# Warm-up matmuls on the tensor engine at the start of the fused attention, mixing and expert kernel, with their operand buffer and semaphore

A Trainium2 kernel in raw Bass, reviewed for correctness before it was run.

## The reference

~~~python
import numpy as np
import jax
import jax.numpy as jnp
def _softmax(x, axis=-1):
    return jax.nn.softmax(x, axis=axis)
def _gelu(x):
    return jax.nn.gelu(x, approximate=True)
def _silu(x):
    return jax.nn.silu(x)
def _sigmoid(x):
    return jax.nn.sigmoid(x)
def _layernorm(x, axis=-1, eps=1e-05):
    m = jnp.mean(x, axis=axis, keepdims=True)
    v = jnp.var(x, axis=axis, keepdims=True)
    return (x - m) / jnp.sqrt(v + eps)
def _scatter_add(tgt, idx, src, axis=0):
    return tgt.at[idx].add(src)
def _segment_sum(src, seg, n):
    return jax.ops.segment_sum(src, seg, n)
kernel_name = 'mk_perceiver_d1_seqx_r2_d69334'
def setup_inputs(seed: int=0):
    np.random.seed(seed)
    _w = jnp.asarray
    def _rec_inputs():
        import jax
        import jax.numpy as jnp
        _rk = jax.random.key(seed)
        x = -0.0002928 + 1 * jax.random.normal(jax.random.fold_in(_rk, 1), (32, 32, 512), jnp.float32)
        _lenS = 32 - jax.random.randint(jax.random.fold_in(_rk, 7), (32,), 0, max(1, 32 // 4) + 1, jnp.int32)
        _lenS2 = 257 - jax.random.randint(jax.random.fold_in(_rk, 8), (32,), 0, max(1, 257 // 4) + 1, jnp.int32)
        _ctx_1024P = jax.random.normal(jax.random.fold_in(_rk, 11), (32, 16, 512), jnp.float32)
        _ctx_1024c = jax.random.dirichlet(jax.random.fold_in(_rk, 511), 0.3 * jnp.ones((16,), jnp.float32), (32, 257))
        _ctx_1024t = jnp.einsum('bsk,bkd->bsd', _ctx_1024c, _ctx_1024P)
        _ctx_1024t = _ctx_1024t * jax.lax.rsqrt(jnp.mean(jnp.square(_ctx_1024t)) + 1e-12) * 0.953939
        ctx_1024 = -1.39393e-06 + 0.999914 * (_ctx_1024t + 0.3 * jax.random.normal(jax.random.fold_in(_rk, 611), (32, 257, 512), jnp.float32))
        _validS = jnp.arange(32)[None, :] < _lenS[:, None]
        _validS2 = jnp.arange(257)[None, :] < _lenS2[:, None]
        _causal = jnp.tril(jnp.ones((32, 32), dtype=bool))
        mask_1x1xSxS2_ik0 = jnp.where(jnp.broadcast_to(_validS2[0:1, None, None, :], (1, 1, 32, 257)), 0, 1).astype(jnp.int32)
        return (x, ctx_1024, mask_1x1xSxS2_ik0)
    x, ctx_1024, mask_1x1xSxS2_ik0 = _rec_inputs()
    def _L0_xattn_setup():
        import jax, jax.numpy as jnp
        import numpy as np
        B, S, D, H = (2, 1024, 512, 16)
        DK = D // H
        key = jax.random.key(seed)
        ks = jax.random.split(key, 12)
        std = 1.0 / np.sqrt(D)
        inp = {'query': jax.random.normal(ks[0], (B, S, D), jnp.float32), 'key': jax.random.normal(ks[1], (B, S, D), jnp.float32), 'value': jax.random.normal(ks[2], (B, S, D), jnp.float32), 'mask': jnp.tril(jnp.ones((S, S), jnp.int32))[None, None, :, :], 'Wq': jax.random.normal(ks[3], (D, D), jnp.float32) * std, 'bq': jax.random.normal(ks[4], (D,), jnp.float32) * std, 'Wk': jax.random.normal(ks[5], (D, D), jnp.float32) * std, 'bk': jax.random.normal(ks[6], (D,), jnp.float32) * std, 'Wv': jax.random.normal(ks[7], (D, D), jnp.float32) * std, 'bv': jax.random.normal(ks[8], (D,), jnp.float32) * std, 'Wo': jax.random.normal(ks[9], (D, D), jnp.float32) * std, 'bo': jax.random.normal(ks[10], (D,), jnp.float32) * std}
        return inp
    _L0_xattn_all = _L0_xattn_setup()
    _L0_xattn_in = {k: v for k, v in _L0_xattn_all.items() if k in ('Wq', 'bq', 'Wk', 'bk', 'Wv', 'bv', 'Wo', 'bo')}
    del _L0_xattn_all
    def _L0_attn_setup():
        import jax, jax.numpy as jnp
        import numpy as np
        D = 512
        def _bind(a, b):
            return jnp.fft.irfft(jnp.fft.rfft(a, axis=-1) * jnp.fft.rfft(b, axis=-1), n=a.shape[-1], axis=-1)
        def _unbind(s, q):
            return jnp.fft.irfft(jnp.fft.rfft(s, axis=-1) * jnp.conj(jnp.fft.rfft(q, axis=-1)), n=q.shape[-1], axis=-1)
        key = jax.random.key(seed)
        ks = jax.random.split(key, 7)
        scale = 1.0 / np.sqrt(D)
        x = jax.random.normal(ks[0], (4, 2048, D), dtype=jnp.float32)
        Wq = jax.random.normal(ks[1], (D, D), dtype=jnp.float32) * scale
        Wk = jax.random.normal(ks[2], (D, D), dtype=jnp.float32) * scale
        Wv = jax.random.normal(ks[3], (D, D), dtype=jnp.float32) * scale
        bq = jnp.zeros((D,), jnp.float32)
        bk = jnp.zeros((D,), jnp.float32)
        bv = jnp.zeros((D,), jnp.float32)
        return {'x': x, 'Wq': Wq, 'bq': bq, 'Wk': Wk, 'bk': bk, 'Wv': Wv, 'bv': bv}
    _L0_attn_all = _L0_attn_setup()
    _L0_attn_in = {k: v for k, v in _L0_attn_all.items() if k in ('Wq', 'bq', 'Wk', 'bk', 'Wv', 'bv')}
    del _L0_attn_all
    def _L0_ffn_setup():
        import jax, jax.numpy as jnp
        import numpy as np
        D = 512
        H = 2048
        E = 8
        B, N = (2, 1024)
        key = jax.random.key(seed)
        ks = jax.random.split(key, 5)
        x = jax.random.normal(ks[0], (B, N, D), dtype=jnp.float32)
        W1 = jax.random.normal(ks[1], (E, D, H), dtype=jnp.float32) / np.sqrt(D)
        W2 = jax.random.normal(ks[2], (E, H, D), dtype=jnp.float32) / np.sqrt(H)
        Wg = jax.random.normal(ks[3], (D, E), dtype=jnp.float32) / np.sqrt(D)
        bg = jax.random.normal(ks[4], (E,), dtype=jnp.float32) * 0.01
        return {'x': x, 'W1': W1, 'W2': W2, 'Wg': Wg, 'bg': bg}
    _L0_ffn_all = _L0_ffn_setup()
    _L0_ffn_in = {k: v for k, v in _L0_ffn_all.items() if k in ('W1', 'W2', 'Wg', 'bg')}
    del _L0_ffn_all
    return {'x': x, 'ctx_1024': ctx_1024, 'mask_1x1xSxS2_ik0': mask_1x1xSxS2_ik0, 'L0_xattn_Wq': _L0_xattn_in['Wq'], 'L0_xattn_bq': _L0_xattn_in['bq'], 'L0_xattn_Wk': _L0_xattn_in['Wk'], 'L0_xattn_bk': _L0_xattn_in['bk'], 'L0_xattn_Wv': _L0_xattn_in['Wv'], 'L0_xattn_bv': _L0_xattn_in['bv'], 'L0_xattn_Wo': _L0_xattn_in['Wo'], 'L0_xattn_bo': _L0_xattn_in['bo'], 'L0_attn_Wq': _L0_attn_in['Wq'], 'L0_attn_bq': _L0_attn_in['bq'], 'L0_attn_Wk': _L0_attn_in['Wk'], 'L0_attn_bk': _L0_attn_in['bk'], 'L0_attn_Wv': _L0_attn_in['Wv'], 'L0_attn_bv': _L0_attn_in['bv'], 'L0_ffn_W1': _L0_ffn_in['W1'], 'L0_ffn_W2': _L0_ffn_in['W2'], 'L0_ffn_Wg': _L0_ffn_in['Wg'], 'L0_ffn_bg': _L0_ffn_in['bg']}
def reference(x, ctx_1024, mask_1x1xSxS2_ik0, L0_xattn_Wq, L0_xattn_bq, L0_xattn_Wk, L0_xattn_bk, L0_xattn_Wv, L0_xattn_bv, L0_xattn_Wo, L0_xattn_bo, L0_attn_Wq, L0_attn_bq, L0_attn_Wk, L0_attn_bk, L0_attn_Wv, L0_attn_bv, L0_ffn_W1, L0_ffn_W2, L0_ffn_Wg, L0_ffn_bg):
    import jax
    import jax.numpy as jnp
    def _L0_xattn_ref(query, key, value, mask, Wq, bq, Wk, bk, Wv, bv, Wo, bo):
        import jax, jax.numpy as jnp
        import numpy as np
        B, S, D, H = (2, 1024, 512, 16)
        DK = D // H
        b = query.shape[0]
        Q = query @ Wq.T + bq
        K = key @ Wk.T + bk
        V = value @ Wv.T + bv
        Q = Q.reshape(b, -1, H, DK).transpose(0, 2, 1, 3)
        K = K.reshape(b, -1, H, DK).transpose(0, 2, 1, 3)
        V = V.reshape(b, -1, H, DK).transpose(0, 2, 1, 3)
        scores = jnp.einsum('bhqd,bhkd->bhqk', Q, K) / jnp.sqrt(jnp.float32(DK))
        scores = jnp.where(mask == 0, -jnp.inf, scores)
        weights = jax.nn.softmax(scores, axis=-1)
        attn = jnp.einsum('bhqk,bhkd->bhqd', weights, V)
        attn = attn.transpose(0, 2, 1, 3).reshape(b, -1, D)
        return attn @ Wo.T + bo
    def _L0_attn_ref(x, Wq, bq, Wk, bk, Wv, bv):
        import jax, jax.numpy as jnp
        import numpy as np
        D = 512
        def _bind(a, b):
            return jnp.fft.irfft(jnp.fft.rfft(a, axis=-1) * jnp.fft.rfft(b, axis=-1), n=a.shape[-1], axis=-1)
        def _unbind(s, q):
            return jnp.fft.irfft(jnp.fft.rfft(s, axis=-1) * jnp.conj(jnp.fft.rfft(q, axis=-1)), n=q.shape[-1], axis=-1)
        q = jnp.einsum('bsd,de->bse', x, Wq) + bq
        k = jnp.einsum('bsd,de->bse', x, Wk) + bk
        v = jnp.einsum('bsd,de->bse', x, Wv) + bv
        x_k = _bind(k, v)
        s = jnp.sum(x_k, axis=1, keepdims=True)
        out = _unbind(s, q)
        return out
    def _L0_ffn_ref(x, W1, W2, Wg, bg):
        import jax, jax.numpy as jnp
        import numpy as np
        D = 512
        H = 2048
        E = 8
        B, N = (2, 1024)
        b, n, d = x.shape
        e = Wg.shape[1]
        xf = x.reshape(b * n, d)
        logits = xf @ Wg + bg
        one_hot = jax.nn.one_hot(jnp.argmax(logits, axis=-1), e, dtype=x.dtype)
        h = jax.nn.gelu(jnp.einsum('td,edh->eth', xf, W1), approximate=True)
        y = jnp.einsum('eth,ehd->etd', h, W2)
        out = jnp.einsum('etd,te->td', y, one_hot)
        return out.reshape(b, n, d)
    x = x + _L0_xattn_ref(_layernorm(x, axis=-1), ctx_1024, ctx_1024, mask_1x1xSxS2_ik0, L0_xattn_Wq, L0_xattn_bq, L0_xattn_Wk, L0_xattn_bk, L0_xattn_Wv, L0_xattn_bv, L0_xattn_Wo, L0_xattn_bo)
    x = x + _L0_attn_ref(_layernorm(x, axis=-1), L0_attn_Wq, L0_attn_bq, L0_attn_Wk, L0_attn_bk, L0_attn_Wv, L0_attn_bv)
    x = x + _L0_ffn_ref(_layernorm(x, axis=-1), L0_ffn_W1, L0_ffn_W2, L0_ffn_Wg, L0_ffn_bg)
    return x
_drawn_inputs = setup_inputs
def setup_inputs(seed=0):
    import zlib
    import numpy as np
    out = dict(_drawn_inputs(seed))
    spreads = {'L0_attn_bq': (0.0, 0.1), 'L0_attn_bk': (0.0, 0.1), 'L0_attn_bv': (0.0, 0.1)}
    factors = {'L0_xattn_bk': 64.0,
     'L0_ffn_W1': 57.772,
     'L0_ffn_W2': 48.014,
     'L0_ffn_Wg': 51.044,
     'L0_ffn_bg': 64.0}
    for name, (base, spread) in spreads.items():
        noise = np.random.default_rng([zlib.crc32(name.encode()), seed]).standard_normal(out[name].shape)
        drawn = base * np.exp(spread * noise) if base else spread * noise
        out[name] = jnp.asarray(drawn.astype(out[name].dtype))
    for name, factor in factors.items():
        out[name] = (out[name] * factor).astype(out[name].dtype)
    return out
~~~

## The kernel before

This version passed the check below.

Parts that the change does not touch are left out, as marked.

~~~python
from contextlib import ExitStack
from itertools import count
import concourse.bass as bass
from concourse import mybir
F32 = mybir.dt.float32
F16 = mybir.dt.float16
I32 = mybir.dt.int32
U32 = mybir.dt.uint32
ALU = mybir.AluOpType
ACT = mybir.ActivationFunctionType
AX_X = mybir.AxisListType.X
P = 128
B, S, D = 32, 32, 512
L = 257
H = 16
DK = D // H
KC = D // P
HC = P // DK
T = B * S
NT = T // P
PB = 2
STEPS = B // PB
EARLY_STEPS = 8
BIAS_TILES = {2: (0, 1), 4: (2, 3), 6: (4, 5), 7: (6, 7)}
LAST_ROWS = 4 * PB * (D // P)
LM = 256
PAIRS = PB * KC
P_BLOCKS = 2 * KC * LM // P + 1
E, FF = 8, 2048
FC = FF // P
CAP = 160
CB = CAP - P
ROUNDS = -(-T // CAP)
PIECES = 8
NF = D // 2
HT = NT // 2
EPS = 1e-5
SX = 2.0 ** 8
SW = 2.0 ** 12
SK = 2.0 ** 6
SP_ = 2.0 ** 12
SF = 2.0 ** 8
SG = 2.0 ** 6
S2 = 2.0 ** 7
SH = 2.0 ** 3
NEG = -1e30
ISD = 1.0 / (float(DK) ** 0.5)
def perceiver_block(nc, i, out):
    ctx = ExitStack()
    with ctx:
        def sem(name):
            return ctx.enter_context(nc.semaphore(name))
        KB = 1024
        arena = ctx.enter_context(nc.sbuf_tensor("arena", [P, 204 * KB // 4], F32))
        banks = [ctx.enter_context(nc.psum_tensor(f"bank{n}", [P, 512], F32)) for n in range(8)]
        BA, BB, BC, BD, BE, BF, BG, BH = banks
        PROJ_BANKS = (BA, BB, BE)
        SCORE_BANKS = (BC, BD, BF, BH)
        HALF = P // 2
        TR_BANKS = (BE, BF, BG, BH)
        FOLD_BANKS = (BC, BA, BD, BB)
        H_BANKS = (BA, BB, BE, BF)
        FIRST_BANKS = (BG, BH, BA, BB)
# ... lines 64 to 137 left out
        wo_off = xa.at
        wo = [xa.take([KC, D], F16) for _ in range(2)]
        attT = [xa.take([KC, T], F16) for _ in range(2)]
        lnT = attT
        stage_off = xa.at
        ctx_stage = [xa.take([KC, PB * LM], F32) for _ in range(2)]
        ctx_all = xa.take([4, KC, PB * LM], F16)
        ctx_hl = [[ctx_all[:, 2 * n + z] for z in range(2)] for n in range(2)]
        wq = ctx_hl[1]
        kT_off = xa.at
        kT = [xa.take([KC, PB, L + 1], F16) for _ in range(2)]
        v_hl = [xa.take([PB * 2, D], F16) for _ in range(2)]
        q_bd = [xa.take([KC, PB, HALF], F16) for _ in range(2)]
        sm_off = xa.at
        sm = xa.take([PAIRS, L], F32)
        p_off = xa.at
        p_rows = [xa.take([P_BLOCKS * P], F16) for _ in range(PB)]
        p_hl = [[z[:, n * KC * LM:(n + 1) * KC * LM].rearrange("p (c x) -> p c x", c=KC) for z in p_rows] for n in range(2)]
        p_last = [z[:, 2 * KC * LM:2 * KC * LM + LAST_ROWS].rearrange("p (r n j) -> p r n j", r=2, n=2) for z in p_rows]
        pt_off = xa.at
        pT = [xa.take([P_BLOCKS, P], F16) for _ in range(PB)]
        p_last_f = xa.take([PAIRS], F32)
        vl_all = xa.take([STEPS, P], F16, parts=LAST_ROWS)
        vl_cur = xa.take([PAIRS, P], F16)
        att_st = [xa.take([KC, PB, 2, S], F16) for _ in range(2)]
        klast = [xa.take([KC, B], F16) for _ in range(2)]
        ctxl_stage = xa.take([KC, B], F32)
        ctxl = [xa.take([KC, B], F16) for _ in range(2)]
        bk_col = xa.take([KC], F32)
        bias_tile = xa.take([D], F32)
        bv_col = xa.take([KC], F32)
        mask_int = view(sm_off, [L], I32)
        q_f = [view(pt_off + n * 2 * KB, [D], F32) for n in range(2)]
        bv_bc = [view(pt_off + 4 * KB + n * KB, [KC, P], F16) for n in range(2)]
        bo_bc = view(pt_off + 6 * KB, [D], F32)
        vlast = [view(sm_off + 2 * KB + n * KB, [D], F16, parts=B) for n in range(2)]
        W_HALF = 4 * KB
        wt_off = 204 * KB - 7 * W_HALF
        assert wt_off >= xa.at
        spare_at = [wt_off, wt_off + 2 * W_HALF, wt_off + 4 * W_HALF]
        a_at = [wt_off + (1 + 2 * n) * W_HALF for n in range(3)]
        wt_stage = [view(a, [KC, D], F32) for a in a_at]
        wt_a = [view(a, [2, D], F32) for a in a_at]
        wt_b = [view(a + W_HALF, [2, D], F32) for a in a_at]
        wt_sum = [view(a, [2, D], F32) for a in spare_at]
        wt = [[[view(base + n * W_HALF // 2, [2, D], F16) for n in range(2)] for base in (a_at[k], spare_at[k])]
              for k in range(3)]
        xhat0 = view(wt_off, [NT, D], F32)
        wq_stage, wk_stage = ctx_stage
        wv_stage, wo_stage = wt_stage[2], view(p_off, [KC, D], F32)
        xhat1 = view(q_off, [NT, D], F32)
        ln1T = [[view(wk_off + (half * 2 + n) * 4 * KB, [KC, D], F16) for n in range(2)] for half in range(2)]
        fa = Region(stage_off, 204 * KB)
        dft_off = fa.at
        dft = [fa.take([2, 2, NF], F16) for _ in range(2)]
        idft = fa.take([KC, NF], F32)
        wf_off = fa.at
        wf = [[fa.take([KC, D], F16) for _ in range(2)] for _ in range(3)]
        assert fa.at <= kT_off
        spec_off = fa.at
        spec = [[fa.take([KC, D], F32) for _ in range(2)] for _ in range(3)]
        after_spec = fa.at
        prod = view(dft_off, [2, D], F32)
        PW = KC * 512
        PIECE = 8 * KB
        e_stage = ([view((172 + 8 * n) * KB, [PW], F32) for n in range(4)]
                   + [view(q_off + n * PIECE, [PW], F32) for n in range(4)])
        assert q_off + 4 * PIECE <= wo_off
        def is_first(n):
            return isinstance(n, int) and n == 0
        def piece_stage(n, k):
            return k % 4 if is_first(n) else k
        def piece_landed(n, k):
            if is_first(n):
                return 16 * (k // 4) + 16
            return n * 16 + 32 if k < 4 else n * 16
        assert wo_off + 3 * PIECE <= dft_off and after_spec + PIECE <= 172 * KB
        piece_at = [wo_off, wo_off + PIECE, wo_off + 2 * PIECE, after_spec,
                    wf_off, wf_off + PIECE, wf_off + 2 * PIECE, dft_off]
        w_hl = [[view(at + n * PIECE // 2, [PW], F16) for n in range(2)] for at in piece_at]
        l2_f = xhat1
        l2_hl = [[view(wk_off + (half * 2 + n) * 4 * KB, [HT, D], F16) for n in range(2)] for half in range(2)]
        def l2_tile(n, t):
            return l2_hl[t // HT][n][:, t % HT]
        ea = Region(spec_off, after_spec)
        l2T = ea.take([NT, 2, KC, P], F16)
        hid_hl = [ea.take([FC, CAP], F16) for _ in range(2)]
        hid_f = [ea.take([2, CAP], F32) for _ in range(4)]
        xs = ea.take([2, KC, CAP], F16)
        x_rows = [ea.take([2 * D], F16), ea.take([2 * D], F16, parts=CB)]
        yT = ea.take([KC, CAP], F32)
        y_rows = [ea.take([D], F32), ea.take([D], F32, parts=CB)]
        x2_rows = [ea.take([D], F32), ea.take([D], F32, parts=CB)]
        names = """x_landed0 x_landed1 x_landed2 ident_landed consts_landed wq_landed wk_landed wv_landed wo_landed ctxl_landed bias_landed
        ctx_landed0 ctx_landed1 dft_landed idft_landed wt_landed0 wt_landed1 wt_landed2 ab_landed out_landed
        vlast_stored vl_landed last_zero last_f32 last_f16 p_last_ready pt_landed0 pt_landed1
        ln_var ln_rstd ln_out tr_ps tr_hi tr_free w_hi w_lo bq_done q_ps q_f32 q_hi q_lo ctxl_split last_ps last_hi last_lo
        bias_ps bias_done x_biased proj_ps proj_hi proj_free split_hi split_lo s_ps s_free s_max s_neg exp_done
        sums_sc recip_done p_hi p_lo q_ready vl_ready pe_waits pv_ps pv_hi pv_free att_copied
        wo_ps x1_done fold_ps fold_hi fold_free wt_sums ab_split abias_ps abias_done wt_hi wt_lo spec_ps spec_done
        products unbound irfft_ps x2_done chain_dve chain_pool pool_waits
        gate_landed l2_shift l2_normal x2_stored l2_stored x_rows_landed own_done xt_ps ids_ps wg_split l2_hi l2_lo lt_ps lt_done logits_ps onehot_done rank_ps count_ps routed
        e_landed0 e_landed1 e_landed2 e_landed3 e_landed4 e_landed5 e_landed6 e_landed7 e_hi e_lo perm_done first_ps xs_done h_ps gelu_done h_hi h_lo
        y_ps y_done yt_ps y_head y_out ids_done rows_landed scattered ranks_moved""".split()
        s = {n: sem(n) for n in names}
        def proj_bank(n):
            return PROJ_BANKS[n % 3]
        pv_rows = BG[:].rearrange("p (c b h q) -> p c b h q", b=PB, c=KC, h=2)
        def mixing_of(st):
            return divmod(st - 2, 2) if 2 <= st < 8 else None
        def from_zero(count):
            return max(count, 0) if isinstance(count, int) else count
        def lnT_tile(n, t):
            return lnT[n][:, :, t * P:(t + 1) * P]
        def ln1T_tile(n, t):
            return ln1T[t // HT][n][:, :, t % HT * P:(t % HT + 1) * P]
        def hl_passes(a, b):
            return ((a[0], b[0]), (a[0], b[1]), (a[1], b[0]))
        block = ctx.enter_context(nc.Block())
        @block.sync
        def _(sp):
            sp.dma_start(x_tok[:, 0:2], i["x_t"][:, 0:2]).then_inc(s["x_landed0"], 16)
            sp.dma_start(x_tok[:, 2:HT], i["x_t"][:, 2:HT]).then_inc(s["x_landed1"], 16)
            sp.dma_start(ident, i["ident"]).then_inc(s["ident_landed"], 16)
            sp.dma_start(wq_stage, i["wq_t"]).then_inc(s["wq_landed"], 16)
            sp.dma_start(x_tok[:, HT:NT], i["x_t"][:, HT:NT]).then_inc(s["x_landed2"], 16)
            for src, dst in ((i["ident16"], ident16), (i["bq"], bq_col), (i["bk"], bk_col),
                             (i["bv"], bv_col), (i["diag"], diag),
                             (i["own_head"], own_head)):
# ... lines 267 to 274 left out
            sp.dma_start(wo_stage, i["wo_t"]).then_inc(s["wo_landed"], 16)
            sp.wait_ge(s["w_lo"], 1)
            sp.dma_start(ctx_stage[0], i["ctx_t"][0]).then_inc(s["ctx_landed0"], 16)
            sp.wait_ge(s["w_lo"], 2)
            sp.dma_start(ctx_stage[1], i["ctx_t"][1]).then_inc(s["ctx_landed1"], 16)
            sp.wait_ge(s["tr_ps"], NT)
            sp.wait_ge(s["w_lo"], 3)
            for n in range(3):
                sp.dma_start(wt_stage[n], i["awt"][n].rearrange("p k c d -> p (k c) d")).then_inc(s[f"wt_landed{n}"], 16)
            for src, dst in ((i["slot_iota"], slot_iota), (i["tri16"], tri16), (i["ones16"], ones16),
                             (i["wg"], wg_stage), (i["bg"].partition_broadcast(P), bg_bc),
                             (i["rank_order"], rank_order), (i["tok_ids"], tok_ids), (i["id_offset"], id_offset)):
                sp.dma_start(dst, src).then_inc(s["gate_landed"], 16)
            sp.wait_ge(s["last_lo"], 2)
            for n in range(2):
                sp.dma_start(i["vlast_dram"][n], vlast[n]).then_inc(s["vlast_stored"], 16)
# ... lines 291 to 295 left out
            def p_transposed(m):
                for b in range(PB):
                    sp.wait_ge(s["p_lo"], m * 8 + (4 + 4 * b))
                    sp.wait_ge(s["p_last_ready"], m * 2 + (1 + b))
                    if m > 0:
                        sp.wait_ge(s["pv_ps"], m * 2 - 1 + b)
                    sp.dma_start_transpose(pT[b], p_rows[b]).then_inc(s[f"pt_landed{b}"], 16)
            def load_ctx(st, par):
                sp.wait_ge(s["split_lo"], st - 1)
# ... lines 305 to 353 left out
        def _(pool):
            g = nc.gpsimd
            def power(n):
                ts = slice(LN_GROUPS[n][0], LN_GROUPS[n][-1] + 1)
                pool.wait_ge(s["ln_var"], n + 1)
                g.tensor_tensor(rstd[:, ts], var_eps[:, ts], minus_half[:, ts], ALU.pow).then_inc(s["ln_rstd"], 1)
            g.memset(minus_half, -0.5).then_inc(s["chain_pool"], 1)
            pool.wait_ge(s["chain_pool"], 1)
# ... lines 362 to 364 left out
            for n in range(KC * 2):
                pool.wait_ge(s["q_f32"], n + 1)
                half, c = divmod(n, KC)
                g.tensor_copy(qT[0][:, c, half * D:(half + 1) * D], q_f[n % 2]).then_inc(s["q_hi"], 1)
            pool.wait_ge(s["q_lo"], KC * 2)
            pool.wait_ge(s["last_lo"], 1)
            pool.wait_ge(s["bias_done"], 1)
            for b in range(PB):
                g.memset(p_rows[b][:, 2 * KC * LM:], 0.0).then_inc(s["last_zero"], 1)
            pool.wait_ge(s["last_zero"], 3)
            def last_keys(m, b):
# ... lines 376 to 409 left out
            def attention_rows(m, last=False):
# ... lines 411 to 424 left out
                pool.sem_inc(s["pool_waits"], 1)
            def step(st, nxt=True):
                last_values(st)
                if not is_first(st):
# ... lines 429 to 440 left out
            step(STEPS - 1, nxt=False)
            attention_rows(STEPS - 1, last=True)
            def l2_lo(t):
                pool.wait_ge(s["l2_hi"], t + 1)
# ... lines 445 to 488 left out
            pool.wait_ge(s["l2_stored"], 64)
            round_(0, True)
            pool.wait_ge(s["routed"], 1)
            with pool.If(pool.value_load(more_rounds[0:1, 0:1], min_val=0, max_val=1) > 0):
# ... lines 493 to 499 left out
        def _(act):
# ... lines 501 to 503 left out
            def weight_hi(dst, src, landed):
                act.wait_ge(s[landed], 16)
                hi(dst[0], src, SW).then_inc(s["w_hi"], 1)
            def tokens_hi(dst, base, half):
                for t in range(half * HT, (half + 1) * HT):
                    act.wait_ge(s["tr_ps"], base + t + 1)
                    hi(dst(0, t), TR_BANKS[t % 4][:].rearrange("p (c x) -> p c x", c=KC), SX
                       ).then_inc(s["tr_hi"], 1)
            weight_hi(wq, wq_stage, "wq_landed")
            tokens_hi(lnT_tile, 0, 0)
            act.wait_ge(s["bq_done"], 1)
            for n in range(KC * 2):
                if n == 1:
                    weight_hi(wk, wk_stage, "wk_landed")
                if n == 3:
                    tokens_hi(lnT_tile, 0, 1)
                act.wait_ge(s["q_ps"], n + 1)
                act.wait_ge(s["q_lo"], from_zero(n - 1))
                c = n % KC
                a.activation(q_f[n % 2], (BC, BD)[n % 2][:], ACT.Identity, bias=bq_scaled[:, c:c + 1],
                             scale=1.0 / SW).then_inc(s["q_f32"], 1)
                if n == 4:
                    act.wait_ge(s["ctxl_landed"], 16)
                    hi(ctxl[0], ctxl_stage, SX).then_inc(s["ctxl_split"], 1)
                    act.wait_ge(s["ab_split"], 1)
                    hi(ab[0], ab_sd, SW).then_inc(s["ab_split"], 1)
# ... lines 530 to 532 left out
                if n == 6:
                    act.wait_ge(s["ctx_landed0"], 16)
                    hi(ctx_hl[0][0], ctx_stage[0], SX).then_inc(s["split_hi"], 1)
            act.wait_ge(s["last_ps"], 1)
            hi(klast[0], BE[:, 0:KC * B].rearrange("p (c b) -> p c b", c=KC), SK / (SX * SW)).then_inc(s["last_hi"], 1)
            act.wait_ge(s["last_ps"], 2)
            hi(vlast[0], BF[0:B, :], 1.0 / SW).then_inc(s["last_hi"], 1)
            def mixing_weights_hi(k, n):
                act.wait_ge(s["wt_sums"], 2 * k + 2)
# ... lines 542 to 544 left out
            def fold_hi(n):
                act.wait_ge(s["fold_ps"], n + 1)
                hi(wf[n // KC][0][:, n % KC, :], FOLD_BANKS[n % 4][:], SF / (SW * SW)).then_inc(s["fold_hi"], 1)
            def step(st, par, landed, cur=True, prev=True, nxt=True, mixing=None):
                n0 = st * 8
                def k_hi(c):
# ... lines 551 to 617 left out
            def l2_split(t):
                if t in LN_GROUPS[5]:
                    act.wait_ge(s["l2_normal"], t - HT + 1)
                else:
                    act.wait_ge(s["ln_out"], 2 * NT + (t + 1 if t < HT else t - 1))
                hi(l2_tile(0, t), l2_f[:, t, :], 1.0).then_inc(s["l2_hi"], 1)
            def gate_transpose_out(t):
# ... lines 625 to 656 left out
            for k in range(4, PIECES - 1):
                piece_hi(0, k)
            def expert(n, prev=True, nxt=True):
                for k in range(FC // 2):
                    act.wait_ge(s["h_ps"], n * 8 + k + 1)
# ... lines 662 to 692 left out
        def _(dve):
            v = nc.vector
            chain = count(1)
            def lo(dst, src, scale, h):
                return v.scalar_tensor_tensor(dst, src, scale, h, ALU.mult, ALU.subtract)
            def variances(ts, scale=1.0):
                for t in ts:
                    last = v.bn_aggr(mean_var[:, t, :], stats[:, t, :])
                last.then_inc(s["chain_dve"], 1)
                dve.wait_ge(s["chain_dve"], next(chain))
                v.tensor_scalar(var_eps[:, ts[0]:ts[-1] + 1], mean_var[:, ts[0]:ts[-1] + 1, 1], EPS, scale, ALU.add,
                                ALU.mult).then_inc(s["ln_var"], 1)
            def normalise(n, dst):
                dve.wait_ge(s["ln_rstd"], n + 1)
                for t in LN_GROUPS[n]:
                    v.tensor_scalar(dst[:, t, :], x_tok[:, t, :], mean_var[:, t, 0:1], rstd[:, t:t + 1],
                                    ALU.subtract, ALU.mult).then_inc(s["ln_out"], 1)
            def tokens_lo(dst, base, ts):
                for t in ts:
                    dve.wait_ge(s["tr_hi"], base + t + 1)
                    lo(dst(1, t), TR_BANKS[t % 4][:].rearrange("p (c x) -> p c x", c=KC), SX, dst(0, t)
                       ).then_inc(s["tr_free"], 1)
            def weight_lo(n, w, src):
                dve.wait_ge(s["w_hi"], n + 1)
                lo(w[1], src, SW, w[0]).then_inc(s["w_lo"], 1)
            def token_stats(half):
                for t in LN_GROUPS[half]:
                    dve.wait_ge(s[f"x_landed{min(t // 2, 2)}"], 16)
                    last = v.bn_stats(stats[:, t, :], x_tok[:, t, :])
                last.then_inc(s["chain_dve"], 1)
                dve.wait_ge(s["chain_dve"], next(chain))
                variances(LN_GROUPS[half])
            token_stats(0)
            normalise(0, xhat0)
            weight_lo(0, wq, wq_stage)
            dve.wait_ge(s["consts_landed"], 16 * (6 + HC))
            v.tensor_scalar(bq_scaled, bq_col, SX, None, ALU.mult).then_inc(s["bq_done"], 1)
            tokens_lo(lnT_tile, 0, range(HT))
            token_stats(1)
            v.tensor_scalar(mask_bias, mask_int, 0.0, NEG, ALU.is_equal, ALU.mult)
            k_bias = [kT[n][:, :, :, L] for n in range(2)]
            bk_all = bk_col.unsqueeze(2).broadcast_to((P, KC, PB))
            v.tensor_scalar(k_bias[0], bk_all, SK, None, ALU.mult).then_inc(s["chain_dve"], 1)
            dve.wait_ge(s["chain_dve"], next(chain))
            lo(k_bias[1], bk_all, SK, k_bias[0])
            normalise(1, xhat0)
            def query_lo(n):
                half, c = divmod(n, KC)
                cols = slice(half * D, (half + 1) * D)
                dve.wait_ge(s["q_hi"], n + 1)
                v.tensor_tensor(qT[1][:, c, cols], q_f[n % 2], qT[0][:, c, cols], ALU.subtract).then_inc(s["q_lo"], 1)
            query_lo(0)
            query_lo(1)
            tokens_lo(lnT_tile, 0, range(HT, NT))
            weight_lo(1, wk, wk_stage)
            query_lo(2)
            bv_all = bv_col.unsqueeze(2).broadcast_to((P, KC, P))
            v.tensor_scalar(bv_bc[0], bv_all, SW, None, ALU.mult).then_inc(s["chain_dve"], 1)
            dve.wait_ge(s["chain_dve"], next(chain))
            lo(bv_bc[1], bv_all, SW, bv_bc[0])
            dve.wait_ge(s["ab_landed"], 16)
            v.tensor_tensor(ab_sd[:, 0], ab_stage[:, 0], ab_stage[:, 1], ALU.add)
            v.tensor_tensor(ab_sd[:, 1], ab_stage[:, 0], ab_stage[:, 1], ALU.subtract).then_inc(s["ab_split"], 1)
            query_lo(3)
            query_lo(4)
            dve.wait_ge(s["ctxl_split"], 1)
            lo(ctxl[1], ctxl_stage, SX, ctxl[0]).then_inc(s["ctxl_split"], 1)
            dve.wait_ge(s["ab_split"], 2)
            lo(ab[1], ab_sd, SW, ab[0]).then_inc(s["ab_split"], 1)
# ... lines 762 to 767 left out
            query_lo(7)
            dve.wait_ge(s["last_hi"], 1)
            lo(klast[1], BE[:, 0:KC * B].rearrange("p (c b) -> p c b", c=KC), SK / (SX * SW), klast[0]
               ).then_inc(s["last_lo"], 1)
            dve.wait_ge(s["last_hi"], 2)
            lo(vlast[1], BF[0:B, :], 1.0 / SW, vlast[0]).then_inc(s["last_lo"], 1)
            dve.wait_ge(s["bias_landed"], 16)
            dve.wait_ge(s["bias_ps"], 1)
# ... lines 776 to 788 left out
            def fold_lo(n):
                dve.wait_ge(s["fold_hi"], n + 1)
                lo(wf[n // KC][1][:, n % KC, :], FOLD_BANKS[n % 4][:], SF / (SW * SW), wf[n // KC][0][:, n % KC, :]
                   ).then_inc(s["fold_free"], 1)
            def step(st, par, cur=True, prev=True, nxt=True, mixing=None):
                n0 = st * 8
                def k_lo(c):
# ... lines 796 to 888 left out
            def x1(t):
                dve.wait_ge(s["wo_ps"], t + 1)
                v.scalar_tensor_tensor(x_tok[:, t, :], (BE, BF, BA, BB)[t % 4][:], 1.0 / (SX * SW), x_tok[:, t, :],
                                       ALU.mult, ALU.add).then_inc(s["x1_done"], 1)
                dve.wait_ge(s["x1_done"], t + 1)
# ... lines 894 to 960 left out
            def x2(t):
                bank = (BA, BB, BE, BF)[t % 4]
                even, odd = bank[:, 0:NF], bank[:, NF:D]
                both = x_tok[:, t, :].rearrange("p (h n) -> p h n", h=2)
# ... lines 965 to 995 left out
            for n, (t, u) in ((5, LN_GROUPS[5]), (6, LN_GROUPS[6])):
# ... lines 997 to 1000 left out
                if n == 5:
                    dve.wait_ge(s["ln_rstd"], n + 1)
                    v.scalar_tensor_tensor(shift[:, t:u + 1], mean_var[:, t:u + 1, 0], -1.0, rstd[:, t:u + 1],
                                           ALU.mult, ALU.mult).then_inc(s["l2_shift"], 1)
# ... lines 1005 to 1059 left out
            def rows_out(n):
# ... lines 1061 to 1063 left out
                v.tensor_tensor(y_rows[1], BF[0:CB, :], x2_rows[1], ALU.add).then_inc(s["y_out"], 1)
            def expert(n, prev=True, nxt=True, first=False):
                for k in range(FC // 2):
                    dve.wait_ge(s["h_hi"], n * 8 + k + 1)
# ... lines 1068 to 1085 left out
            def round_(r, first):
# ... lines 1087 to 1110 left out
                rows_out(r * E + (E - 1))
            round_(0, True)
            dve.wait_ge(s["routed"], 1)
            with dve.If(dve.value_load(more_rounds[0:1, 0:1], min_val=0, max_val=1) > 0):
                with dve.Fori(1, ROUNDS) as r:
                    v.tensor_scalar(own_rank, own_rank, -float(CAP), None, ALU.add).then_inc(s["ranks_moved"], 1)
                    dve.wait_ge(s["scattered"], r * (32 * E))
                    dve.wait_ge(s["ranks_moved"], r)
                    round_(r, False)
        @block.tensor
        def _(pe):
            m = nc.tensor
            def product(out_ap, pairs):
                pairs = list(pairs)
                for n, (w, x) in enumerate(pairs):
                    last = m.matmul(out_ap, w, x, start=(n == 0), stop=(n == len(pairs) - 1))
                return last
            def split_product(out_ap, w, x, wi, xi):
                return product(out_ap, [(u[wi(c)], z[xi(c)]) for c in range(KC) for u, z in hl_passes(w, x)])
            def transpose_tokens(base, src, half):
                for t in range(half * HT, (half + 1) * HT):
                    pe.wait_ge(s["ln_out"], base + t + 1)
                    pe.wait_ge(s["tr_free"], from_zero(base + t - 3))
                    for c in range(KC):
                        last = m.transpose(TR_BANKS[t % 4][:, c * P:(c + 1) * P], src[:, t, c * P:(c + 1) * P], ident)
                    last.then_inc(s["tr_ps"], 1)
            def queries(ns):
                for n in ns:
                    half, c = divmod(n, KC)
                    pe.wait_ge(s["q_f32"], from_zero(n - 1))
                    split_product((BC, BD)[n % 2][:], wq, lnT,
                                  lambda k: (slice(None), k, slice(c * P, (c + 1) * P)),
                                  lambda k: (slice(None), k, slice(half * D, (half + 1) * D))).then_inc(s["q_ps"], 1)
            pe.wait_ge(s["ident_landed"], 16)
            transpose_tokens(0, xhat0, 0)
            pe.wait_ge(s["w_hi"], 1)
            pe.wait_ge(s["tr_hi"], HT)
            for n in range(2):
                for k in range(KC):
                    m.matmul((BC, BD)[n][:], wq[0][:, k, n * P:(n + 1) * P], lnT[0][:, k, 0:D], start=(k == 0), stop=False)
            pe.wait_ge(s["tr_free"], HT)
            pe.wait_ge(s["w_lo"], 1)
            for n in range(2):
                for k in range(KC):
                    for u, z in ((0, 1), (1, 0)):
                        last = m.matmul((BC, BD)[n][:], wq[u][:, k, n * P:(n + 1) * P], lnT[z][:, k, 0:D],
                                        start=False, stop=(k == KC - 1 and u == 1))
                last.then_inc(s["q_ps"], 1)
            queries(range(2, 3))
            transpose_tokens(0, xhat0, 1)
            queries(range(3, KC))
            pe.wait_ge(s["tr_free"], NT)
            queries(range(KC, 2 * KC))
            pe.wait_ge(s["w_lo"], 3)
            pe.wait_ge(s["ctxl_split"], 2)
            for c in range(KC):
                last = split_product(BE[:, c * B:(c + 1) * B], wk, ctxl,
                                     lambda k: (slice(None), k, slice(c * P, (c + 1) * P)),
                                     lambda k: (slice(None), k, slice(None)))
            last.then_inc(s["last_ps"], 1)
            split_product(BF[0:B, :], ctxl, wv, lambda k: (slice(None), k, slice(None)),
                          lambda k: (slice(None), k, slice(None))).then_inc(s["last_ps"], 1)
            pe.wait_ge(s["w_lo"], 4)
            split_product(BG[:], bv_bc, wo, lambda k: (slice(None), k, slice(None)),
                          lambda k: (slice(None), k, slice(None))).then_inc(s["bias_ps"], 1)
            def fold(n):
# ... lines 1177 to 1187 left out
            def context_chunk(st, z, k):
                if isinstance(st, int):
                    return ctx_hl[st % 2][z][:, k, :]
                return ctx_all[:, bass.ds(st % 2 * 2 + z, 1), k, :].rearrange("p a x -> p (a x)")
            def step(st, cur=True, prev=True):
                n0 = st * 8
                if cur:
# ... lines 1195 to 1239 left out
                if not prev:
                    pe.wait_ge(s["last_lo"], 2)
                k_proj(2)
                k_proj(3)
# ... lines 1244 to 1277 left out
            for t in range(NT):
                pe.wait_ge(s["x1_done"], from_zero(t - 3))
                if t == 2:
                    pe.wait_ge(s["fold_free"], 3 * KC)
                split_product((BE, BF, BA, BB)[t % 4][:], attT, wo,
                              lambda k: (slice(None), k, slice(t * P, (t + 1) * P)),
                              lambda k: (slice(None), k, slice(None))).then_inc(s["wo_ps"], 1)
# ... lines 1285 to 1288 left out
            pe.wait_ge(s["x1_done"], NT)
            pe.wait_ge(s["tr_free"], NT + HT)
            def spectra(ns):
                for n in ns:
# ... lines 1293 to 1297 left out
            def back(t, parity):
                pe.wait_ge(s["x2_done"], from_zero(t - 3))
                pe.wait_ge(s["unbound"], 2 * (t // HT) + parity + 1)
                return product((BA, BB, BE, BF)[t % 4][:, parity * NF:(parity + 1) * NF],
                               [(spec[1][t // HT][:, c, t % HT * P:(t % HT + 1) * P], idft[:, c, :])
                                for c in (2 * parity, 2 * parity + 1)])
# ... lines 1304 to 1319 left out
            spectra(range(6, 12))
            pe.wait_ge(s["tr_free"], 2 * NT)
            spectra(range(12, 18))
            pe.wait_ge(s["idft_landed"], 16)
# ... lines 1324 to 1346 left out
            pe.wait_ge(s["onehot_done"], 1)
            m.matmul(BD[:, 0:NT * E], tri16, onehot16.rearrange("p t e -> p (t e)"), start=True, stop=False)
            for k in range(NT - 1):
                last = m.matmul(BD[:, (k + 1) * E:NT * E].rearrange("p (t e) -> p t e", e=E), ones16,
# ... lines 1351 to 1377 left out
            def rows(n):
# ... lines 1379 to 1383 left out
                last.then_inc(s["yt_ps"], 1)
            def expert(n, prev=True, nxt=True, first=False):
                pe.wait_ge(s["xs_done"], n * 2 + 2)
                for k in range(FC // 2):
# ... lines 1388 to 1401 left out
                    pe.wait_ge(s["e_lo"], n * 8 + 5 + c)
                    pe.wait_ge(s["y_done"], from_zero(n * 4 + c - 1))
                    w = [z.rearrange("p (f d) -> p f d", f=FC) for z in w_hl[4 + c]]
                    for f in range(FC):
                        if c == 0 and f % 2 == 0:
                            pe.wait_ge(s["h_lo"], n * 8 + f // 2 + 1)
                        for u, z in ((0, 0), (0, 1), (1, 0)):
                            last = m.matmul((BC, BD)[c % 2][:, 0:CAP], w[u][:, f, :], hid_hl[z][:, f, :],
                                            start=(f == 0 and u + z == 0), stop=(f == FC - 1 and u == 1))
                    last.then_inc(s["y_ps"], 1)
                    if c == 0 and prev:
                        pe.wait_ge(s["gelu_done"], n * 8 + 8)
                        rows(n - 1)
                    if nxt and c == (1 if first else 0):
                        token_transposes(n + 1)
            def round_(r, first=False):
                if first:
                    first_gather()
                else:
                    slot_ids(r)
                    token_transposes(r * E)
                expert(r * E, prev=False, first=first)
                with pe.Fori(1, E - 1) as e:
                    expert(r * E + e)
                expert(r * E + (E - 1), nxt=False)
                rows(r * E + (E - 1))
            round_(0, True)
            with pe.If(pe.value_load(more_rounds[0:1, 0:1], min_val=0, max_val=1) > 0):
                with pe.Fori(1, ROUNDS) as r:
                    round_(r)
SPEC_ORDER = [(m, 2 * a + r, h) for h in range(2) for a in range(2) for m in (1, 2, 0) for r in range(2)]
EARLY_PIECES = (1, 7, 13, 19)
LN_GROUPS = [range(HT), range(HT, NT)] * 2 + [range(HT), range(HT, HT + 2), range(HT + 2, NT)]
def host_constants():
    import numpy as np
    n = np.arange(D)
    f = np.concatenate([np.arange(0, NF, 2), np.arange(1, NF, 2)])
    ang = 2 * np.pi * ((n[:, None] * f[None, :]) % D) / D
    h = NF // 2
    fwd = np.concatenate([np.cos(ang)[:, :h], -np.sin(ang)[:, :h], np.cos(ang)[:, h:], -np.sin(ang)[:, h:]], 1)
    fwd[:, h] = np.where(n % 2, -1.0, 1.0)
    inv = fwd.T * (2.0 / D)
    inv[0] /= 2
    inv[h] /= 2
    fs = fwd[:NF] * SW
    hi = fs.astype(np.float16)
    dft16 = np.stack([hi, (fs - hi).astype(np.float16)])
    def chunks(a):
        return np.ascontiguousarray(a.reshape(KC, P, -1).swapaxes(0, 1))
    return {
        "dft16": np.ascontiguousarray(dft16.reshape(2, 2, P, 2, NF).transpose(0, 2, 3, 1, 4)),
        "idft": chunks(inv[:, :NF].astype(np.float32)),
        "ident": np.eye(P, dtype=np.float32),
        "ident16": np.eye(P, dtype=np.float16),
        "own_head": np.tile(np.repeat(np.eye(2, dtype=np.float32), DK, 0), (2, 1)),
        "slot_iota": np.tile(np.arange(1, CAP + 1, dtype=np.float32), (P, 1)),
        "tri16": np.triu(np.ones((P, P), np.float16), 1),
        "ones16": np.ones((P, P), np.float16),
        "rank_order": np.tile(np.arange(E, 0, -1, dtype=np.float32), (P, 1)),
        "tok_ids": np.stack([np.arange(T), np.arange(T) - 2 * T], 1).reshape(NT, P, 2).swapaxes(0, 1).astype(np.float16),
        "id_offset": np.tile(np.array([0, 2 * T], np.float32), (P, 1)),
        "diag": np.tile(np.eye(PAIRS, dtype=np.float32), (LAST_ROWS // PAIRS, 1)),
    }
def lay_out(x, ctx_1024, mask_1x1xSxS2_ik0, L0_xattn_Wq, L0_xattn_bq, L0_xattn_Wk, L0_xattn_bk, L0_xattn_Wv,
            L0_xattn_bv, L0_xattn_Wo, L0_xattn_bo, L0_attn_Wq, L0_attn_bq, L0_attn_Wk, L0_attn_bk, L0_attn_Wv,
# ... lines 1467 to 1490 left out
def kernel(**inputs):
# ... lines 1492 to 1496 left out
    i = {n: nc.dram_tensor(f"in_{n}", a.shape, mybir.dt.from_np(a.dtype), kind="ExternalInput").ap()
         for n, a in arrays.items()}
    i["vlast_dram"] = nc.dram_tensor("vlast_dram", (2, B, D), F16, kind="Internal").ap()
    i["l2_dram"] = nc.dram_tensor("l2_dram", (T, 2 * D), F16, kind="Internal").ap()
    i["x2_dram"] = nc.dram_tensor("x2_dram", (T, D), F32, kind="Internal").ap()
    out = nc.dram_tensor("out", (B, S, D), F32, kind="ExternalOutput").ap()
# ... lines 1503 to 1506 left out
~~~

## The change

The tensor engine idles at the start while the first token tiles load and are normalised, so its clock is still low when real work begins. The change has the vector engine fill a small fp16 buffer with ones as its first instruction. The tensor engine then runs `FILLERS = 28` full-width matmuls on that buffer into bank `BA`, whose result is discarded. The buffer borrows the front of `p_rows[0]`, which attention does not need until much later, so no new SBUF is taken.

~~~diff
--- before.py
+++ after.py
@@ -166,8 +166,9 @@
         bk_col = xa.take([KC], F32)
         bias_tile = xa.take([D], F32)
         bv_col = xa.take([KC], F32)
         mask_int = view(sm_off, [L], I32)
+        fill = p_rows[0][:, 0:P + D]
         q_f = [view(pt_off + n * 2 * KB, [D], F32) for n in range(2)]
         bv_bc = [view(pt_off + 4 * KB + n * KB, [KC, P], F16) for n in range(2)]
         bo_bc = view(pt_off + 6 * KB, [D], F32)
         vlast = [view(sm_off + 2 * KB + n * KB, [D], F16, parts=B) for n in range(2)]
@@ -230,9 +231,9 @@
         x2_rows = [ea.take([D], F32), ea.take([D], F32, parts=CB)]
         names = """x_landed0 x_landed1 x_landed2 ident_landed consts_landed wq_landed wk_landed wv_landed wo_landed ctxl_landed bias_landed
         ctx_landed0 ctx_landed1 dft_landed idft_landed wt_landed0 wt_landed1 wt_landed2 ab_landed out_landed
         vlast_stored vl_landed last_zero last_f32 last_f16 p_last_ready pt_landed0 pt_landed1
-        ln_var ln_rstd ln_out tr_ps tr_hi tr_free w_hi w_lo bq_done q_ps q_f32 q_hi q_lo ctxl_split last_ps last_hi last_lo
+        fill_ready ln_var ln_rstd ln_out tr_ps tr_hi tr_free w_hi w_lo bq_done q_ps q_f32 q_hi q_lo ctxl_split last_ps last_hi last_lo
         bias_ps bias_done x_biased proj_ps proj_hi proj_free split_hi split_lo s_ps s_free s_max s_neg exp_done
         sums_sc recip_done p_hi p_lo q_ready vl_ready pe_waits pv_ps pv_hi pv_free att_copied
         wo_ps x1_done fold_ps fold_hi fold_free wt_sums ab_split abias_ps abias_done wt_hi wt_lo spec_ps spec_done
         products unbound irfft_ps x2_done chain_dve chain_pool pool_waits
@@ -721,8 +722,9 @@
                     last = v.bn_stats(stats[:, t, :], x_tok[:, t, :])
                 last.then_inc(s["chain_dve"], 1)
                 dve.wait_ge(s["chain_dve"], next(chain))
                 variances(LN_GROUPS[half])
+            v.memset(fill, 1.0).then_inc(s["fill_ready"], 1)
             token_stats(0)
             normalise(0, xhat0)
             weight_lo(0, wq, wq_stage)
             dve.wait_ge(s["consts_landed"], 16 * (6 + HC))
@@ -1140,8 +1142,11 @@
                     pe.wait_ge(s["q_f32"], from_zero(n - 1))
                     split_product((BC, BD)[n % 2][:], wq, lnT,
                                   lambda k: (slice(None), k, slice(c * P, (c + 1) * P)),
                                   lambda k: (slice(None), k, slice(half * D, (half + 1) * D))).then_inc(s["q_ps"], 1)
+            pe.wait_ge(s["fill_ready"], 1)
+            for _ in range(FILLERS):
+                m.matmul(BA[:], fill[:, 0:P], fill[:, P:], start=True, stop=True)
             pe.wait_ge(s["ident_landed"], 16)
             transpose_tokens(0, xhat0, 0)
             pe.wait_ge(s["w_hi"], 1)
             pe.wait_ge(s["tr_hi"], HT)
@@ -1430,8 +1435,9 @@
                 with pe.Fori(1, ROUNDS) as r:
                     round_(r)
 SPEC_ORDER = [(m, 2 * a + r, h) for h in range(2) for a in range(2) for m in (1, 2, 0) for r in range(2)]
 EARLY_PIECES = (1, 7, 13, 19)
+FILLERS = 28
 LN_GROUPS = [range(HT), range(HT, NT)] * 2 + [range(HT), range(HT, HT + 2), range(HT + 2, NT)]
 def host_constants():
     import numpy as np
     n = np.arange(D)
~~~

## The check

The check is the build for the chip, then a run in the instruction-level simulator with its race detector on. The run must end, and the outputs must be finite and agree with the reference within bounds. The ways it can end:

A. it passes
B. a data race: two accesses to the same memory (SBUF, PSUM or DRAM) that nothing orders, a PSUM bank conflict among them
C. a semaphore race: a wait that different increments can meet, or an increment or clear that is not ordered with a wait and can change what the wait sees
D. deadlock or hang: instructions wait on each other for ever, whether the build finds the cycle, the simulator stops, or the run times out
E. NaN or inf turns up in an output or on the way
F. wrong values: finite, but they differ from the reference by more than the check allows
G. a read of memory that was never written or still holds another tile's data, or an access out of bounds
H. the build refuses the kernel: no space, an operand or instruction that the hardware rules do not allow, or a check of the builder such as low-precision accumulation
I. the chip stops the program with an error

## The review, before the run

**Where `fill` lives (highest risk).** `fill = p_rows[0][:, 0:P + D]` is 640 fp16 elements, or 1280 bytes per partition, starting at `p_off`. Three other uses of those bytes matter.

- Attention writes `p_rows[0]` in step 0. That is behind the projections and scores, so behind PE work that follows the fillers in PE program order.
- The Pool engine runs `g.memset(p_rows[b][:, 2 * KC * LM:], 0.0)`. It starts at element 2048, past `fill`.
- `wo_stage` is `view(p_off, [KC, D], F32)`, which covers 8 KB from `p_off`. All 1280 bytes of `fill` lie inside it.

**What orders `wo_stage` against `fill`.** The sync queue writes it with `sp.dma_start(wo_stage, i["wo_t"]).then_inc(s["wo_landed"], 16)`. The first wait shown on that queue is `sp.wait_ge(s["w_lo"], 1)`, on the line after it. The visible DMAs before it (x, ident, wq, constants) carry no wait.

Eight lines are hidden. They have to hold the body of the constants loop, the `HC` extra loads counted by `16 * (6 + HC)`, and probably the wk, wv, ctxl, ab and bias loads. None of these needs a wait:
- `wk_stage` is `ctx_stage[1]`, which is fresh memory.
- `wv_stage` starts at `wt_off` + 20 KB, past the 16 KB of `xhat0`.
- `wo_stage` ends 512 bytes before `pt_off`, since the two `p_rows` take 8704 bytes, so it misses `q_f`.

Before the change nothing touched `p_off` earlier, so this load could safely be issued at once.

Now there are two earlier users: `v.memset(fill, 1.0)` on DVE, and 28 matmuls on PE reading `fill[:, 0:P]` and `fill[:, P:]`. `fill_ready` orders DVE before PE only. The diff adds no wait on the sync queue, so memset against DMA write, and matmul read against DMA write, are both unordered.

To close this, the sync queue could take a wait before the load on something that follows the fillers on PE, such as one on `tr_ps`. The only one shown, `sp.wait_ge(s["tr_ps"], NT)`, comes after the load.

**Timing does not excuse it.** By the rates in the Trainium skill's page "TensorE: Matmul & The Clock Gate", an N=512 matmul takes about 427 ns cold and 216 ns warm. Twenty-eight of them span roughly 8 µs, while the sync queue issues its opening loads without blocking. If the memset came late, part of Wo would be overwritten. The discarded filler results would not matter.

**Bank BA.** The fillers are the first writers, each with `start=True, stop=True`. The Trainium skill's page "PSUM — Partial Sum Buffer" says such a first matmul clears the accumulate bits and overwrites. Later users of `BA` are PE groups that start again, in PE order. ACT and DVE read `BA` only after semaphores that those later groups raise. Safe.

**Semaphores.** `fill_ready` gets one increment and one wait for 1, outside any loop, and is in `names`. The memset waits for nothing, so PE cannot hang on it. `chain_dve` counting is unchanged. Safe.

**Shapes and dtypes.** The stationary operand is [128, 128] fp16, the moving one [128, 512] fp16, and the output one full fp32 bank. The memset covers every element read. `FILLERS` is a module global resolved at call time. Safe.

**Numerics.** Each filler output is 128.0, is finite, and is overwritten before any read. Safe.

**Least trust:** the alias of `fill` with `wo_stage` at `p_off`.

Chances: A 6%, B 87%, C 1%, D 1%, E 1%, F 2%, G 1%, H 1%, I 0%.

Forecast: B

## The result

The version failed with a data race.

~~~text
RaceCondition: Single-core race (core 0)
WRITE(arena) without proper synchronization with prior op READ(arena) which is PE instruction #28, but this WRITE is only synchronized with PE instructions through #0. The current op is SDMA packets on HWDGE queue of SP (qSPDynamicHW) engines 0,1,2,3,4,5,6,7,8,9,10,11,12,13,14,15 (#20 on engine 0).
Prior Instruction I-4624 :  PE Matmult out=[dt.float32@bank0_set:[[512, 128], [1, 512]]] in=[dt.float16@arena_set+72880:[[104448, 128], [1, 512]], dt.float16@arena_set+72752:[[104448, 128], [1, 128]]] start_tensor_calc=True stop_tensor_calc=True tile_size=(128, 128) tile_position=(0, 0) 
Current Instruction I-72 :  SP DMACopy out=[dt.float32@arena_set+36376:[[52224, 128], [1, 2048]]] in=[dt.float32@in_wo_t_set:[[2048, 128], [1, 2048]]] queue=qSPDynamicHW mode=Copy oob_is_err=True cce_op=AluOpType.bypass single_packet=False ant_dge_precooked=True  update:S[wo_landed]+=16
~~~

## The repair

A later version passed the same check. Against the failing version:

~~~diff
--- before.py
+++ after.py
@@ -160,20 +160,20 @@
         vl_all = xa.take([STEPS, P], F16, parts=LAST_ROWS)
         vl_cur = xa.take([PAIRS, P], F16)
         att_st = [xa.take([KC, PB, 2, S], F16) for _ in range(2)]
         klast = [xa.take([KC, B], F16) for _ in range(2)]
         ctxl_stage = xa.take([KC, B], F32)
         ctxl = [xa.take([KC, B], F16) for _ in range(2)]
         bk_col = xa.take([KC], F32)
         bias_tile = xa.take([D], F32)
         bv_col = xa.take([KC], F32)
+        fill = xa.take([P + D], F16)
         mask_int = view(sm_off, [L], I32)
-        fill = p_rows[0][:, 0:P + D]
         q_f = [view(pt_off + n * 2 * KB, [D], F32) for n in range(2)]
         bv_bc = [view(pt_off + 4 * KB + n * KB, [KC, P], F16) for n in range(2)]
         bo_bc = view(pt_off + 6 * KB, [D], F32)
         vlast = [view(sm_off + 2 * KB + n * KB, [D], F16, parts=B) for n in range(2)]
         W_HALF = 4 * KB
         wt_off = 204 * KB - 7 * W_HALF
         assert wt_off >= xa.at
         spare_at = [wt_off, wt_off + 2 * W_HALF, wt_off + 4 * W_HALF]
         a_at = [wt_off + (1 + 2 * n) * W_HALF for n in range(3)]
~~~

## Why

**The lines.** The change places the filler operands at `fill = p_rows[0][:, 0:P + D]`. The buffers `p_rows` begin at `p_off`. The existing line `wv_stage, wo_stage = wt_stage[2], view(p_off, [KC, D], F32)` stages the Wo weights at that same offset.

**The addresses in the message.** The tool prints offsets in elements of each operand's dtype.

- The matmul's stationary operand starts at fp16 element 72752, which is byte 145504 of the row. That is `fill[:, 0:P]`.
- The moving operand starts at fp16 element 72880, which is 128 elements later. That is `fill[:, P:]`.
- The DMA's destination starts at fp32 element 36376, which is also byte 145504. It covers 2048 fp32 elements, or 8192 bytes.

`fill` takes 640 × 2 = 1280 bytes. The DMA therefore overwrites all of it, both operands of the matmul included.

**The missing order.** `s["fill_ready"]` makes PE wait for the DVE memset. Nothing makes the sync queue wait for PE before the Wo load. The DMA is `sp.dma_start(wo_stage, i["wo_t"]).then_inc(s["wo_landed"], 16)`. The first wait shown in the sync stream on a semaphore that PE raises, `sp.wait_ge(s["tr_ps"], NT)`, comes later in the code. The message says that the write "is only synchronized with PE instructions through #0", so no wait on the queue before the load covers the matmul, hidden lines included.

The detector took the read by PE instruction #28 as the prior operation and the Wo write as the current one. It objects that only timing kept them in that order. Before the change no PE instruction read these bytes that early, and that version passed.

**The repair.** Two lines act as one: `fill = xa.take([P + D], F16)` is added and the alias on `p_rows[0]` is removed. `fill` now has 1280 bytes of its own per partition, so the Wo load shares no byte with the memset or the fillers. This removes the conflict itself. No wait is added, so the early Wo load and the fillers can still overlap in time.

The new allocation sits ahead of `assert wt_off >= xa.at`. The repaired version built, so it still fits there. The repair touches neither `FILLERS`, nor the `fill_ready` semaphore, nor bank `BA`. The repaired version passed with them as they were.

The later regions, such as `fa = Region(stage_off, 204 * KB)`, are laid over the same part of the arena. The repaired version passed with the race detector on, so nothing unordered was found there.

**What is not settled.** The message names only the PE read. In the code shown, nothing orders the memset against the Wo load either, but some lines ahead of the load are hidden and no message reports that pair. A wait on the sync queue ahead of the load for a semaphore raised after the fillers should also order the accesses, at the price of a later Wo load (not run). Whether the fillers gain any time is not shown.

## On a chip

The reported pair alone would do little: the filler products in `BA` are discarded, so reading half-loaded Wo bytes changes no output, as the code shows. The harmful order is the memset landing after the Wo load, which would overwrite part of Wo. The Trainium skill's page "Trainium Architecture — The Big Picture" says that unsynchronised access by independent engines is a real hazard, but the memset is DVE's first instruction and the load is well down the sync queue, so that order looks unlikely; no chip run is shown.

## The review in hindsight

The review was right. The deciding step was to list every view that starts at `p_off` instead of trusting that attention uses `p_rows` much later. That gave "All 1280 bytes of `fill` lie inside it", and the message confirms the identical start byte.

It then asked what the sync queue waits for before the Wo load, and noted that `sp.wait_ge(s["tr_ps"], NT)` "comes after the load". For the hidden lines it argued from the addresses of the other staging buffers that no wait was needed there. The report's "through #0" shows that no wait there covers the fillers.

It put the memset and the matmul read on one footing. Only the read is reported, and the two differ in consequence: the read feeds a discarded result, while a late memset would corrupt Wo. The review did say both of these things, so this is no real flaw.

## What to carry to other kernels

When a change borrows a buffer as scratch, list every view that overlaps its bytes, at whatever offset it starts, not only the uses of the borrowed name. For each one, find the wait that orders its next access after the last scratch access, and any earlier access before the first scratch write. A DMA early in a queue, issued without a wait because its destination was untouched until then, becomes a race when an engine uses those bytes first and nothing orders the two. Discarding the scratch result does not remove the conflict; separate memory did.
